# A change to a kernel

A Trainium2 kernel in Tile for eight cores. Each change is traced through the code before it is run; then its result is given, and at the end why.

## The inputs

From the reference program:

~~~python
kernel_name = 'mk_recurrent_d2_jaxref_r8_05c400'
~~~

The reference program's inputs, by name, type and shape, before any split over the cores:

~~~text
L0_attn_X: bfloat16 [4, 1024, 128]
L0_attn_W_qkv: bfloat16 [128, 3072]
L0_attn_W_out: bfloat16 [1024, 128]
L0_ffn_router_w: bfloat16 [8, 128]
L0_ffn_w_fc: bfloat16 [8, 512, 128]
L0_ffn_w_proj: bfloat16 [8, 128, 512]
L0_ffn_shared_fc: bfloat16 [512, 128]
L0_ffn_shared_proj: bfloat16 [128, 512]
L1_attn_dt: bfloat16 [64]
L1_attn_A: bfloat16 [64]
L1_attn_Bmat: bfloat16 [128, 64]
L1_attn_C: bfloat16 [64, 128]
L1_attn_D: bfloat16 [128]
L1_attn_norm_w: bfloat16 [128]
L1_ffn_w_gate: bfloat16 [352, 128]
L1_ffn_w_up: bfloat16 [352, 128]
L1_ffn_w_down: bfloat16 [128, 352]
~~~

## The kernel

This version passes the check below.

~~~python
import numpy as np
import concourse.bass as bass
from concourse import mybir
from concourse.masks import make_identity
F32 = mybir.dt.float32
F16 = mybir.dt.float16
BF = mybir.dt.bfloat16
U32 = mybir.dt.uint32
AL = mybir.AluOpType
AF = mybir.ActivationFunctionType
AX = mybir.AxisListType
H = 16
def input_shard_spec():
    return {"L0_attn_X": (("core_a", "core_b"), None, None)}
def kernel(tc, ins, outs):
    nc = tc.nc
    out = outs[0]
    V, A, P, T, S = nc.vector, nc.scalar, nc.gpsimd, nc.tensor, nc.sync
    msk = np.zeros((8, 64, 8), np.float32)
    for c in range(8):
        if c % 2 == 1:
            msk[c, :, c - 1] = 1.0
    msk_d = nc.inline_tensor(msk)
    row0 = np.zeros((128, 2), np.float32)
    row0[1:, 0] = 1.0
    row0[0, 1] = 1.0
    row0_d = nc.inline_tensor(row0)
    from contextlib import ExitStack
    es = ExitStack()
    with es:
        cst = es.enter_context(tc.sbuf_pool(name="cst", bufs=1))
        wk = es.enter_context(tc.sbuf_pool(name="wk", bufs=2))
        qk = es.enter_context(tc.sbuf_pool(name="qk", bufs=3))
        ps = es.enter_context(tc.psum_pool(name="ps", bufs=1))
        wm = ExitStack()
        w2 = wm.enter_context(tc.sbuf_pool(name="w2", bufs=2))
        BANK = dict(mp=0, sc=0, tp=2, av=3, big=4, sp=4, up=4, y0=4, tt=5, gu0=6, y1=6, gu1=0, ss=3)
        def big():
            return ps.tile([128, 2, 512], F32, name="big", bufs=2, offset=8192)
        def bank(tag, shape, dt, bufs=1):
            return ps.tile(shape, dt, name=tag, bufs=bufs, offset=BANK[tag] * 2048)
        X = ins["L0_attn_X"]
        x_all = cst.tile([128, 8, 128], BF, name="x_all")
        S.dma_start(out=x_all[:].rearrange("p (g i) d -> p g (i d)", i=2), in_=X[0, :, :].rearrange("(g p i) d -> p g (i d)", p=128, i=2))
        wqkv = w2.tile([128, 3072], BF, name="wqkv", bufs=1)
        A.dma_start(out=wqkv[:], in_=ins["L0_attn_W_qkv"][:, :])
        r01 = cst.tile([128, 2], F32, name="r01")
        S.dma_start(out=r01[:], in_=row0_d[:, :])
        rw = cst.tile([8, 128], BF, name="rw")
        S.dma_start(out=rw[:], in_=ins["L0_ffn_router_w"][:, :])
        wfc = w2.tile([128, 9, 4, 128], BF, name="wfc", bufs=1)
        wpj = w2.tile([128, 9, 512], BF, name="wpj", bufs=1)
        for e0 in (0, 4):
            S.dma_start(out=wfc[:, e0:e0 + 4], in_=ins["L0_ffn_w_fc"][e0:e0 + 4, :, :].rearrange("e (p c) d -> p e c d", c=4))
            S.dma_start(out=wpj[:, e0:e0 + 4, :], in_=ins["L0_ffn_w_proj"][e0:e0 + 4, :, :].rearrange("e p f -> p e f"))
        S.dma_start(out=wfc[:, 8], in_=ins["L0_ffn_shared_fc"][:, :].rearrange("(p c) d -> p c d", c=4))
        S.dma_start(out=wpj[:, 8, :], in_=ins["L0_ffn_shared_proj"][:, :])
        wg = cst.tile([128, 2, 3, 128], BF, name="wg")
        for i, n in enumerate(("L1_ffn_w_gate", "L1_ffn_w_up")):
            S.dma_start(out=wg[:, i, 0:2, :], in_=ins[n][0:256, :].rearrange("(c p) d -> p c d", p=128))
            S.dma_start(out=wg[0:96, i, 2, :], in_=ins[n][256:352, :])
        wd = cst.tile([128, 352], BF, name="wd")
        S.dma_start(out=wd[:], in_=ins["L1_ffn_w_down"][:, :])
        wout = cst.tile([128, 8, 128], BF, name="wout")
        S.dma_start(out=wout[:], in_=ins["L0_attn_W_out"][:, :].rearrange("(c p) d -> p c d", p=128))
        sdt = cst.tile([64, 2], BF, name="sdt")
        S.dma_start(out=sdt[:, 0:1], in_=ins["L1_attn_dt"][:].rearrange("(s o) -> s o", o=1))
        S.dma_start(out=sdt[:, 1:2], in_=ins["L1_attn_A"][:].rearrange("(s o) -> s o", o=1))
        dtb = cst.tile([128, 64], BF, name="dtb")
        S.dma_start(out=dtb[:], in_=ins["L1_attn_dt"][:].rearrange("(o s) -> o s", o=1).broadcast_to([128, 64]))
        bm = cst.tile([128, 64], BF, name="bm")
        S.dma_start(out=bm[:], in_=ins["L1_attn_Bmat"][:, :])
        cm = cst.tile([65, 128], BF, name="cm")
        S.dma_start(out=cm[0:64, :], in_=ins["L1_attn_C"][:, :])
        S.dma_start(out=cm[64:65, :], in_=ins["L1_attn_D"][:].rearrange("(o d) -> o d", o=1))
        nw = cst.tile([128, 1], BF, name="nw")
        S.dma_start(out=nw[:], in_=ins["L1_attn_norm_w"][:].rearrange("(d o) -> d o", o=1))
        pid = nc.partition_id()
        half = pid % 2
        mk = cst.tile([64, 8], F32, name="mk")
        S.dma_start(out=mk[:], in_=msk_d[bass.ds(pid, 1), :, :].rearrange("o p k -> (o p) k"))
        wz = cst.tile([128, 512], BF, name="wz")
        V.memset(wz[:], 0.0)
        wup = bank("av", [128, 512], F32)
        for i in range(14):
            T.matmul(wup[:], wz[:, 0:128], wz[:], start=True, stop=True)
        eps = cst.tile([128, 2], F32, name="eps")
        V.memset(eps[:, 0:1], 1e-5)
        V.memset(eps[:, 1:2], 1e-11)
        km = cst.tile([128, 1], F32, name="km")
        V.memset(km[:], -1.5 * 2.0**22)
        wu = cst.tile([128, 4], F32, name="wu")
        V.memset(wu[:], 1.0)
        A.activation(wu[:, 1:2], wu[:, 0:1], AF.Sqrt)
        idb = cst.tile([128, 128], BF, name="idb")
        make_identity(nc, idb[:])
        idh = cst.tile([128, 128], F16, name="idh")
        P.tensor_copy(idh[:], idb[:])
        mh = cst.tile([128, 8], F32, name="mh")
        P.memset(mh[:], -0.5)
        def rsqrt(dst, src, eps, n):
            if eps is not None:
                P.tensor_scalar(dst, src, eps, None, AL.add)
                src = dst
            P.tensor_tensor(dst, src, mh[:, 0:n], AL.pow)
        KM = 1.5 * 2.0**22
        def quant(dst, src, nb, tag, wk=wk, floor=1e-12, EA=V, EM=None, ES=V, act=False):
            n = nb * 16
            sv = src.rearrange("p (b k) -> p b k", k=16)
            am = wk.tile([128, nb], F32, name="q_am" + tag)
            V.tensor_reduce(am[:], sv, axis=AX.X, op=AL.max, apply_absolute_value=True)
            sc = wk.tile([128, nb], F32, name="q_sc" + tag)
            V.tensor_scalar(sc[:], am[:], 1.0 / 6.0, floor, AL.mult, AL.max)
            iv = wk.tile([128, nb], F32, name="q_iv" + tag)
            V.reciprocal(iv[:], sc[:])
            a = wk.tile([128, n], F32, name="q_a" + tag)
            av = a[:].rearrange("p (b k) -> p b k", k=16)
            EA.tensor_tensor(av, sv, iv[:].unsqueeze(2).broadcast_to([128, nb, 16]), AL.mult)
            e = wk.tile([128, n], U32, name="q_e" + tag)
            V.tensor_scalar(e[:], a[:].bitcast(U32), 0x7F800000, None, AL.bitwise_and)
            m = wk.tile([128, n], F32, name="q_m" + tag)
            if act:
                A.activation(m[:], e[:].bitcast(F32), AF.Relu, scale=KM, bias=km[:, 0:1])
            else:
                V.tensor_scalar(m[:], e[:].bitcast(F32), 1.0, KM, AL.max, AL.mult)
            t = wk.tile([128, n], F32, name="q_t" + tag)
            if act:
                V.scalar_tensor_tensor(t[:], m[:], KM, a[:], AL.add, AL.add)
                V.scalar_tensor_tensor(t[:], t[:], KM, m[:], AL.subtract, AL.subtract)
            else:
                ES.tensor_tensor(t[:], a[:], m[:], AL.add)
                ES.tensor_tensor(t[:], t[:], m[:], AL.subtract)
            return (EM or EA).tensor_tensor(dst.rearrange("p (b k) -> p b k", k=16), t[:].rearrange("p (b k) -> p b k", k=16), sc[:].unsqueeze(2).broadcast_to([128, nb, 16]), AL.mult)
        xn = w2.tile([128, 8, 128], F16, name="xn", bufs=1)
        xnT = cst.tile([128, 8, 128], F16, name="xnT")
        kT = cst.tile([128, 1024], F16, name="kT")
        Vx = cst.tile([128, 8, 16, 65], F16, name="Vx")
        GT = cst.tile([128, 16, 128], F16, name="GT")
        attn = cst.tile([128, 4, 1024], F16, name="attn")
        attnT = cst.tile([128, 8, 4, 128], F16, name="attnT")
        g0 = cst.tile([128, 4, 128], F32, name="g0")
        rT = cst.tile([128, 8], BF, name="rT")
        wgT = cst.tile([128, 2, 352], F16, name="wgT")
        wdT = cst.tile([128, 3, 128], BF, name="wdT")
        V.memset(Vx[:, :, :, 64], 1.0)
        for hf in range(2):
            mv = wk.tile([128, 4, 2], F32, name="mv%d" % hf)
            st = wk.tile([128, 4, 6], F32, name="st%d" % hf)
            for t in range(4):
                V.bn_stats(st[:, t, :], x_all[:, hf * 4 + t, :])
            for t in range(4):
                V.bn_aggr(mv[:, t, :], st[:, t, :])
            sd = wk.tile([128, 4], F32, name="sd%d" % hf)
            A.activation(sd[:], mv[:, :, 1], AF.Sqrt, bias=eps[:, 0:1])
            rs = wk.tile([128, 4], F32, name="rs%d" % hf)
            V.reciprocal(rs[:], sd[:])
            nm_ = wk.tile([128, 4], F32, name="nm%d" % hf)
            V.scalar_tensor_tensor(nm_[:], mv[:, :, 0], -1.0, rs[:], AL.mult, AL.mult)
            for t in range(4):
                k = hf * 4 + t
                if t < 3:
                    V.tensor_scalar(xn[:, k, :], x_all[:, k, :], mv[:, t, 0:1], rs[:, t:t + 1], AL.subtract, AL.mult)
                else:
                    A.activation(xn[:, k, :], x_all[:, k, :], AF.Identity, scale=rs[:, t:t + 1], bias=nm_[:, t:t + 1])
            tp = bank("mp", [128, 4, 128], F16, 2)
            for t in range(4):
                T.transpose(tp[:, t, :], xn[:, hf * 4 + t, :], idh[:])
            V.tensor_copy(xnT[:, hf * 4:hf * 4 + 4, :], tp[:])
        A.activation(wu[:, 2:3], xn[:, 7, 0:1], AF.Exp, scale=0.0)
        V.tensor_scalar(kT[:], xnT[:].rearrange("p t k -> p (t k)"), r01[:, 0:1], r01[:, 1:2], AL.mult, AL.add)
        xqT = cst.tile([128, 4, 128], F16, name="xqT")
        V.tensor_copy(xqT[:], xnT[:, bass.ds(half * 4, 4), :])
        xqn = w2.tile([128, 4, 128], F16, name="xqn", bufs=1)
        V.tensor_copy(xqn[:], xn[:, bass.ds(half * 4, 4), :])
        x_own = cst.tile([128, 4, 128], BF, name="x_own")
        P.tensor_copy(x_own[:], x_all[:, bass.ds(half * 4, 4), :])
        qrhs = xqT[:].rearrange("p t k -> p (t k)")
        wv3 = wqkv[:].rearrange("p (h d j) -> p j h d", d=64, j=3)
        wqT = w2.tile([128, 8, 128], BF, name="wqT", bufs=1)
        wkT = w2.tile([128, 8, 128], BF, name="wkT", bufs=1)
        gv = GT[:].rearrange("p (c two) i -> p two c i", two=2)
        for hb in range(2):
            for j, w in enumerate((wqT, wkT)):
                tq = bank("mp", [128, 4, 128], BF, 2)
                for i in range(4):
                    c = hb * 4 + i
                    T.transpose(tq[:, i, :], wv3[:, j, 2 * c:2 * c + 2, :].rearrange("p h d -> p (h d)"), idb[:])
                if j == 0:
                    A.mul(w[:, hb * 4:hb * 4 + 4, :], tq[:], 0.125)
                else:
                    V.tensor_copy(w[:, hb * 4:hb * 4 + 4, :], tq[:])
            gab = big()
            gq = gab[:].rearrange("p z (c i) -> p z c i", c=4)
            for i in range(4):
                c = hb * 4 + i
                T.matmul(gq[:, 0, i, :], wqT[0:64, c, :], wkT[0:64, c, :], start=True, stop=True)
                T.matmul(gq[:, 1, i, :], wqT[64:128, c, :], wkT[64:128, c, :], start=True, stop=True)
            g00 = wk.tile([128, 2, 4], F32, name="g00")
            V.tensor_copy(g00[:], gq[:, :, :, 0])
            for z in range(2):
                V.tensor_tensor(gv[:, z, hb * 4:hb * 4 + 4, :], gq[:, z], g00[:, z, :].unsqueeze(2).broadcast_to([128, 4, 128]), AL.subtract)
        tr = bank("tp", [128, 8], BF)
        T.transpose(tr[:], rw[:], idb[0:8, 0:8])
        V.tensor_copy(rT[:], tr[:])
        lg = bank("tp", [128, 4, 8], F32)
        for t in range(4):
            T.matmul(lg[:, t, :], xqT[:, t, :], rT[:], start=True, stop=True)
        l = wk.tile([128, 4, 8], F32, name="l")
        V.tensor_copy(l[:], lg[:])
        lm = wk.tile([128, 4, 8], F32, name="lm")
        for t in range(4):
            V.max(lm[:, t, :], l[:, t, :])
        ld = wk.tile([128, 4, 8], F32, name="ld")
        V.tensor_tensor(ld[:], l[:], lm[:, :, 0:1].broadcast_to([128, 4, 8]), AL.subtract)
        sel = wk.tile([128, 4, 8], F32, name="sel")
        V.tensor_tensor(sel[:], l[:], lm[:, :, 1:2].broadcast_to([128, 4, 8]), AL.is_ge)
        ex = wk.tile([128, 4, 8], F32, name="ex")
        A.activation(ex[:], ld[:], AF.Exp)
        eh = wk.tile([128, 4, 8], F32, name="eh")
        A.activation(eh[:], ld[:], AF.Exp, scale=0.5)
        rr = wk.tile([128, 4, 8], F32, name="rr")
        V.tensor_tensor(rr[:], eh[:], sel[:], AL.mult)
        zs = wk.tile([128, 4], F32, name="zs")
        V.tensor_reduce(zs[:], ex[:], axis=AX.X, op=AL.add)
        V.tensor_tensor(ex[:], ex[:], sel[:], AL.mult)
        z2 = wk.tile([128, 4], F32, name="z2")
        V.tensor_reduce(z2[:], ex[:], axis=AX.X, op=AL.add)
        zf = wk.tile([128, 4], F32, name="zf")
        V.tensor_scalar(zf[:], zs[:], 1e-9, None, AL.mult)
        V.tensor_tensor(z2[:], z2[:], zf[:], AL.max)
        rden = wk.tile([128, 4], F32, name="rden")
        rsqrt(rden[:], z2[:], None, 4)
        rw_ = wk.tile([128, 4, 8], F32, name="rw_")
        V.tensor_tensor(rw_[:], rr[:], rden[:].unsqueeze(2).broadcast_to([128, 4, 8]), AL.mult)
        def vproj(t):
            vp = big()
            for n in range(2):
                T.matmul(vp[:, n, :], xnT[:, t, :], wv3[:, 2, n * 8:(n + 1) * 8, :], start=True, stop=True)
            A.copy(Vx[:, t, :, 0:64], vp[:].rearrange("p n (h d) -> p (n h) d", d=64))
        qs, nms, avs, pTs = {}, {}, {}, {}
        last_mm = [None]
        def prep_q(s):
            g, h = divmod(s, H)
            qp = bank("tp", [128, 256], F32)
            T.matmul(qp[:], GT[:, h, :], xqT[:, g * 2:g * 2 + 2, :].rearrange("p t k -> p (t k)"), start=True, stop=True)
            qs[s] = qk.tile([128, 256], F16, name="qh", bufs=7)
            A.copy(qs[s][:], qp[:])
            nms[s] = qk.tile([128, 2], F16, name="nm", bufs=4)
        def maxpass1(s, i):
            m2 = qk.tile([128, 2], F32, name="m2")
            for n in range(2):
                mp = bank("mp", [128, 512], F32, 2)
                T.matmul(mp[:], qs[s][:, i * 128:(i + 1) * 128], kT[:, n * 512:(n + 1) * 512], start=True, stop=True)
                V.tensor_reduce(m2[:, n:n + 1], mp[:], axis=AX.X, op=AL.max)
            V.tensor_reduce(nms[s][:, i:i + 1], m2[:], axis=AX.X, op=AL.max, negate=True)
        def maxpass(s, i):
            mp = big()
            for n in range(2):
                T.matmul(mp[:, n, :], qs[s][:, i * 128:(i + 1) * 128], kT[:, n * 512:(n + 1) * 512], start=True, stop=True)
            return V.tensor_reduce(nms[s][:, i:i + 1], mp[:].rearrange("p n k -> p (n k)"), axis=AX.X, op=AL.max, negate=True)
        def maxfin(s):
            for i in range(2):
                S.dma_start(out=qs[s][0:1, i * 128:(i + 1) * 128], in_=nms[s][:, i:i + 1])
        def score(s, u):
            sc = bank("sc", [128, 2, 256], F32, 2)
            for i in range(2):
                kt = u * 2 + i
                last_mm[0] = T.matmul(sc[:, i, :], kT[:, kt * 128:(kt + 1) * 128], qs[s][:], start=True, stop=True)
            return A.activation(pTs[s][:, u * 2:u * 2 + 2, :], sc[:], AF.Exp)
        def avpass(s, i):
            if i == 0:
                avs[s] = bank("av", [128, 2, 65], F32)
            for kt in range(8):
                T.matmul(avs[s][:, i, :], pTs[s][:, kt, i * 128:(i + 1) * 128], Vx[:, kt, s % H, :], start=(kt == 0), stop=(kt == 7), skip_group_check=True)
        def avfin(s, eng=None):
            g, h = divmod(s, H)
            av = avs.pop(s)
            rc = qk.tile([128, 2], F32, name="rc")
            V.reciprocal(rc[:], av[:, :, 64])
            if eng is V or h % 2 == 0:
                V.tensor_tensor(attn[:, g * 2:g * 2 + 2, h * 64:(h + 1) * 64], av[:, :, 0:64], rc[:].unsqueeze(2).broadcast_to([128, 2, 64]), AL.mult)
            else:
                for i in range(2):
                    A.mul(attn[:, g * 2 + i, h * 64:(h + 1) * 64], av[:, i, 0:64], rc[:, i:i + 1])
            del pTs[s]
        def attn_T(g, c):
            ta = bank("tp", [128, 2, 128], F16)
            for i in range(2):
                T.transpose(ta[:, i, :], attn[:, g * 2 + i, c * 128:(c + 1) * 128], idh[:])
            A.copy(attnT[:, c, g * 2:g * 2 + 2], ta[:])
        y = bank("av", [128, 4, 128], F32)
        order = [8] + list(range(8))
        wts = {}
        def moe_w(e):
            tw = bank("tp", [128, 8, 128], BF)
            for c in range(4):
                T.transpose(tw[:, c, :], wfc[:, e, c, :], idb[:])
            for c in range(4):
                T.transpose(tw[:, 4 + c, :], wpj[:, e, :].rearrange("p (f c) -> p c f", c=4)[:, c, :], idb[:])
            w = w2.tile([128, 8, 128], BF, name="wT", bufs=3)
            V.tensor_copy(w[:], tw[:])
            rhs = qrhs
            if e < 8:
                xs = w2.tile([128, 4, 128], F16, name="xs")
                P.tensor_tensor(xs[:], xqn[:], rw_[:, :, e:e + 1].broadcast_to([128, 4, 128]), AL.mult)
                tx = bank("tp", [128, 4, 128], F16)
                for t in range(4):
                    T.transpose(tx[:, t, :], xs[:, t, :], idh[:])
                xsT = w2.tile([128, 4, 128], F16, name="xsT", bufs=3)
                V.tensor_copy(xsT[:], tx[:])
                rhs = xsT[:].rearrange("p t k -> p (t k)")
            wts[e] = (w, rhs)
        prep_q(0)
        prep_q(1)
        moe_w(order[0])
        vproj(0)
        for n, e in enumerate(order):
            if n < 8:
                moe_w(order[n + 1])
            w, rhs = wts.pop(e)
            hs = w2.tile([128, 4, 512], F16, name="hs")
            hq = w2.tile([128, 4, 512], F16, name="hq")
            for c2 in range(2):
                z = big()
                for i in range(2):
                    T.matmul(z[:, i, :], w[:, c2 * 2 + i, :], rhs, start=True, stop=True)
                sl = slice(c2 * 2, c2 * 2 + 2)
                A.activation(hs[:, sl, :], z[:], AF.Relu)
                V.tensor_tensor(hq[:, sl, :], hs[:, sl, :], hs[:, sl, :], AL.mult)
            if n < 7:
                vproj(n + 1)
            if n < 6:
                maxpass1(n // 2, n % 2)
                if n % 2 == 1:
                    maxfin(n // 2)
            if n in (2, 4):
                prep_q(n // 2 + 1)
            for c in range(4):
                for t in range(4):
                    T.matmul(y[:, t, :], hq[:, c, t * 128:(t + 1) * 128], w[:, 4 + c, :],
                             start=(n == 0 and c == 0 and t == 0), stop=(n == 8 and c == 3), skip_group_check=True)
        yf = w2.tile([128, 4, 128], F32, name="yf")
        V.tensor_scalar(yf[:], y[:], 0.5, None, AL.mult)
        th = w2.tile([128, 4, 128], F32, name="th")
        A.activation(th[:], yf[:], AF.Tanh)
        P.tensor_scalar(th[:], th[:], 1.0, None, AL.add)
        P.tensor_tensor(g0[:], th[:], yf[:], AL.mult)
        wm.close()
        pt = es.enter_context(tc.sbuf_pool(name="pt", bufs=3, reuse_waits="tile"))
        w4 = es.enter_context(tc.sbuf_pool(name="w4", bufs=1, reuse_waits="tile"))
        wgq = cst.tile([128, 2, 3, 128], F16, name="wgq")
        wdq = cst.tile([128, 384], BF, name="wdq")
        def consts(i):
            if i < 2:
                P.memset(wg[96:128, i, 2, :], 0.0)
                quant(wgq[:, i].rearrange("p c d -> p (c d)"), wg[:, i].rearrange("p c d -> p (c d)"), 24, "w", w4, EA=P, ES=P)
            else:
                P.memset(wdq[:, 352:384], 0.0)
                for t in range(4):
                    P.memset(hq2[t][:, 352:384], 0.0)
                quant(wdq[:, 0:352], wd[:], 22, "w", w4, EA=P, ES=P)
        def consts_T(i):
            if i < 2:
                tg = bank("tp", [128, 3, 128], F16)
                for c in range(3):
                    T.transpose(tg[:, c, :], wgq[:, i, c, :], idh[:])
                A.copy(wgT[:, i, :], tg[:].rearrange("p c d -> p (c d)")[:, 0:352])
                return
            td = bank("tp", [128, 3, 128], BF)
            for c in range(3):
                T.transpose(td[:, c, :], wdq[:, c * 128:(c + 1) * 128], idb[:])
            A.copy(wdT[:], td[:])
        hq2 = [cst.tile([128, 384], BF, name="hq2_%d" % t) for t in range(4)]
        nwf = cst.tile([128, 1], F32, name="nwf")
        bms = cst.tile([128, 64], F16, name="bms")
        sf = cst.tile([64, 4], F32, name="sf")
        ab = cst.tile([64, 512], F32, name="ab")
        ap = cst.tile([64, 512], F32, name="ap")
        zz = cst.tile([64, 512], F32, name="zz")
        xst = cst.tile([65, 512], F16, name="xst")
        aph = cst.tile([64, 512], F16, name="aph")
        cs0 = cst.tile([64, 128], F16, name="cs0")
        def ssm_consts():
            P.tensor_copy(nwf[:], nw[:])
            dtf = cst.tile([128, 64], F32, name="dtf")
            A.activation(dtf[:], dtb[:], AF.Tanh, scale=0.5)
            P.tensor_scalar(dtf[:], dtf[:], 0.5, 0.5, AL.mult, AL.add)
            P.tensor_tensor(dtf[:], dtf[:], bm[:], AL.mult)
            P.tensor_scalar(bms[:], dtf[:], nwf[:], None, AL.mult)
            A.activation(sf[:, 0:1], sdt[:, 0:1], AF.Tanh, scale=0.5)
            P.tensor_scalar(sf[:, 0:1], sf[:, 0:1], 0.5, 0.5, AL.mult, AL.add)
            A.activation(sf[:, 1:2], sdt[:, 1:2], AF.Abs)
            P.tensor_tensor(sf[:, 2:3], sf[:, 0:1], sf[:, 1:2], AL.mult)
            A.activation(sf[:, 3:4], sf[:, 2:3], AF.Exp, scale=-1.0)
            P.memset(ab[:], 1.0)
            P.tensor_scalar(ab[:], ab[:], sf[:, 3:4], None, AL.mult)
            P.memset(zz[:], 0.0)
            P.memset(xst[64:65, :], 1.0)
            V.tensor_tensor_scan(ap[:], ab[:], zz[:], 1.0, AL.mult, AL.add)
            P.tensor_copy(aph[:], ap[:])
        x2 = cst.tile([128, 4, 128], F32, name="x2")
        xn2 = cst.tile([128, 4, 128], F32, name="xn2")
        un = w4.tile([128, 4, 128], F16, name="un")
        uT = w4.tile([128, 2, 128, 2], F16, name="uT")
        xq = w4.tile([128, 4, 128], F16, name="xq")
        xq2T = w4.tile([128, 4, 128], F16, name="xq2T")
        stt = cst.tile([64, 512], F32, name="stt")
        gt = cst.tile([128, 4, 128], F32, name="gt")
        mvA = wk.tile([128, 2, 2], F32, name="mvA", bufs=1)
        rsA = wk.tile([128, 2, 2], F32, name="rsA", bufs=1)
        def wout_mm(sp, g, cs):
            for c in cs:
                for i in range(2):
                    T.matmul(sp[:, i, :], attnT[:, c, g * 2 + i, :], wout[:, c, :], start=(c == 0 and i == 0), stop=(c == 7), skip_group_check=True)
        def stats(ts, mv):
            st = wk.tile([128, 2, 6], F32, name="stb")
            for i in range(2):
                V.bn_stats(st[:, i, :], x2[:, ts.start + i, :])
            for i in range(2):
                V.bn_aggr(mv[:, i, :], st[:, i, :])
        def scan(g, up):
            sl = slice(g * 256, g * 256 + 256)
            V.tensor_tensor_scan(stt[:, sl], ab[:, sl], up[:], 0.0 if g == 0 else stt[:, 255:256], AL.mult, AL.add)
            A.copy(xst[0:64, sl], stt[:, sl])
        ga = slice(0, 2)
        hA = {}
        def a_wout():
            sp = bank("tp", [128, 2, 128], F32)
            wout_mm(sp, 0, range(8))
            V.tensor_tensor(x2[:, ga, :], sp[:], g0[:, ga, :], AL.mult)
            P.tensor_tensor(x2[:, ga, :], x2[:, ga, :], x_own[:, ga, :], AL.add)
        def a_ln():
            stats(ga, mvA)
            P.tensor_scalar(rsA[:, 0, :], mvA[:, :, 1], 1e-5, None, AL.add)
            P.tensor_scalar(rsA[:, 1, :], mvA[:, :, 1], 1.0 + 1e-6, 1e-11, AL.mult, AL.add)
            P.tensor_tensor(rsA[:].rearrange("p a b -> p (a b)"), rsA[:].rearrange("p a b -> p (a b)"), mh[:, 0:4], AL.pow)
            for i in range(2):
                P.tensor_scalar(xn2[:, i, :], x2[:, i, :], mvA[:, i, 0:1], rsA[:, 0, i:i + 1], AL.subtract, AL.mult)
            for i in range(2):
                P.tensor_scalar(un[:, i, :], x2[:, i, :], mvA[:, i, 0:1], rsA[:, 1, i:i + 1], AL.subtract, AL.mult)
        def a_ssm():
            tu = bank("tp", [128, 2, 128], F16)
            for i in range(2):
                T.transpose(tu[:, i, :], un[:, i, :], idh[:])
            A.copy(uT[:, 0].rearrange("p k t -> p t k"), tu[:])
        def a_ssm2():
            up = bank("tp", [64, 256], F32)
            T.matmul(up[:], bms[:], uT[:, 0].rearrange("p k t -> p (k t)"), start=True, stop=True)
            scan(0, up)
        def a_xq():
            quant(xq[:, ga, :].rearrange("p t d -> p (t d)"), xn2[:, ga, :].rearrange("p t d -> p (t d)"), 16, "a", w4, EA=P, ES=P)
        def a_xqT():
            tq2 = bank("tp", [128, 2, 128], F16)
            for i in range(2):
                T.transpose(tq2[:, i, :], xq[:, i, :], idh[:])
            A.copy(xq2T[:, ga, :], tq2[:])
        def a_gate(t):
            gp = bank("tp", [128, 352], F32)
            T.matmul(gp[:], xq2T[:, t, :], wgT[:, 0, :], start=True, stop=True)
            hA[t] = [wk.tile([128, 352], F32, name=n + "A") for n in ("th", "gs", "us")]
            A.activation(hA[t][0][:], gp[:], AF.Tanh, scale=0.5)
            A.mul(hA[t][1][:], gp[:], 0.5)
            P.tensor_scalar(hA[t][0][:], hA[t][0][:], 1.0, None, AL.add)
            P.tensor_tensor(hA[t][0][:], hA[t][0][:], hA[t][1][:], AL.mult)
        def a_up(t):
            gp = bank("tp", [128, 352], F32)
            T.matmul(gp[:], xq2T[:, t, :], wgT[:, 1, :], start=True, stop=True)
            A.copy(hA[t][2][:], gp[:])
            P.tensor_tensor(hA[t][0][:], hA[t][0][:], hA[t][2][:], AL.mult)
        def a_hq(t):
            quant(hq2[t][:, 0:352], hA[t][0][:], 22, "a", w4, EA=P, ES=P)
        def a_hT(t):
            th3 = bank("tp", [128, 3, 128], BF)
            for c in range(3):
                T.transpose(th3[:, c, :], hq2[t][:, c * 128:(c + 1) * 128], idb[:])
            hT = wk.tile([128, 3, 128], BF, name="hT")
            A.copy(hT[:], th3[:])
            hA[t] = hT
        def a_y(t):
            yp = bank("tp", [128, 128], F32)
            for c in range(3):
                T.matmul(yp[:], hA[t][:, c, :], wdT[:, c, :], start=(c == 0), stop=(c == 2))
            th = wk.tile([128, 128], F32, name="thy")
            A.activation(th[:], yp[:], AF.Tanh, scale=0.5)
            A.mul(gt[:, t, :], yp[:], 0.5)
            P.tensor_scalar(th[:], th[:], 1.0, None, AL.add)
            P.tensor_tensor(gt[:, t, :], gt[:, t, :], th[:], AL.mult)
        tailA = {17: [a_wout, a_ln], 18: [a_xq], 20: [a_ssm], 21: [a_ssm2, a_xqT], 22: [lambda: a_gate(0), lambda: a_up(0)],
                 23: [lambda: a_gate(1), lambda: a_up(1), lambda: a_hq(0)], 24: [lambda: a_hq(1)],
                 27: [lambda: a_hT(0)], 28: [lambda: a_y(0), lambda: a_hT(1)], 29: [lambda: a_y(1)]}
        NS = 2 * H
        for s_ in range(NS):
            pTs[s_] = pt.tile([128, 8, 256], BF, name="pT")
            last_exp = score(s_, 0)
            if s_ > 0:
                avpass(s_ - 1, 0)
            if s_ + 4 < NS:
                prep_q(s_ + 4)
            last_exp = score(s_, 1)
            if s_ > 0:
                avpass(s_ - 1, 1)
                avfin(s_ - 1)
            if s_ + 3 < NS:
                last_max = maxpass(s_ + 3, 0)
            last_exp = score(s_, 2)
            if s_ + 3 < NS:
                last_max = maxpass(s_ + 3, 1)
            last_exp = score(s_, 3)
            if s_ + 3 < NS:
                maxfin(s_ + 3)
            if s_ >= 2 and s_ % 2 == 0:
                attn_T((s_ - 2) // H, ((s_ - 2) % H) // 2)
            if s_ in (3, 5, 7, 9):
                with tc.issue_after(last_exp.ins), tc.issue_after(last_max.ins):
                    if s_ == 3:
                        ssm_consts()
                    else:
                        consts((s_ - 5) // 2)
            if s_ in (9, 11, 13):
                consts_T((s_ - 9) // 2)
            for f in tailA.get(s_, ()):
                with tc.issue_after(last_exp.ins), tc.issue_after(last_mm[0].ins):
                    f()
        A.activation(wu[:, 3:4], pTs[NS - 1][:, 7, 255:256], AF.Sqrt, scale=0.0, bias=eps[:, 0:1])
        gb = slice(2, 4)
        sp = bank("sp", [128, 2, 128], F32)
        wout_mm(sp, 1, range(7))
        avpass(NS - 1, 0)
        avpass(NS - 1, 1)
        avfin(NS - 1, V)
        attn_T(1, 7)
        wout_mm(sp, 1, [7])
        V.tensor_tensor(x2[:, gb, :], sp[:], g0[:, gb, :], AL.mult)
        V.tensor_tensor(x2[:, gb, :], x2[:, gb, :], x_own[:, gb, :], AL.add)
        mv = wk.tile([128, 2, 2], F32, name="mvb")
        stats(gb, mv)
        sd = wk.tile([128, 2, 2], F32, name="sdb")
        A.activation(sd[:, 0, :], mv[:, :, 1], AF.Sqrt, bias=eps[:, 0:1])
        A.activation(sd[:, 1, :], mv[:, :, 1], AF.Sqrt, scale=1.0 + 1e-6, bias=eps[:, 1:2])
        A.activation(wu[:, 3:4], sd[:, 1, 1:2], AF.Silu, scale=0.0)
        rs = wk.tile([128, 2, 2], F32, name="rsb")
        V.reciprocal(rs[:], sd[:])
        for i in range(2):
            V.tensor_scalar(xn2[:, 2 + i, :], x2[:, 2 + i, :], mv[:, i, 0:1], rs[:, 0, i:i + 1], AL.subtract, AL.mult)
        for i in range(2):
            P.tensor_scalar(un[:, 2 + i, :], x2[:, 2 + i, :], mv[:, i, 0:1], rs[:, 1, i:i + 1], AL.subtract, AL.mult)
        qx = quant(xq[:, gb, :].rearrange("p t d -> p (t d)"), xn2[:, gb, :].rearrange("p t d -> p (t d)"), 16, "x")
        tq2 = bank("tt", [128, 2, 128], F16)
        for i in range(2):
            T.transpose(tq2[:, i, :], xq[:, 2 + i, :], idh[:])
        A.copy(xq2T[:, gb, :], tq2[:])
        tu = bank("tp", [128, 2, 128], F16)
        for i in range(2):
            T.transpose(tu[:, i, :], un[:, 2 + i, :], idh[:])
        A.copy(uT[:, 1].rearrange("p k t -> p t k"), tu[:])
        up = bank("up", [64, 256], F32)
        T.matmul(up[:], bms[:], uT[:, 1].rearrange("p k t -> p (k t)"), start=True, stop=True)
        stl = cst.tile([64, 1], F32, name="stl")
        with tc.issue_after(qx.ins):
            scan(1, up)
            V.tensor_copy(stl[:], stt[:, 511:512])
        sall = cst.tile([64, 8, 1], F32, name="sall")
        with tc.collective(replica_groups=[list(range(8))], shared_outs=[sall[:]], sems=1) as cc:
            (recv,) = cc.sems
            inc = cc.remote_dma_broadcast_einops(sall[:], stl[:], remote_sem=recv, repeat="R p f -> S p R f")
            cc.wait_inc(recv, inc, acquire=[sall[:]])
        mine = [cst.tile([128, 2, 128], BF, name="mine%d" % i) for i in range(2)]
        every = [cst.tile([128, 8, 256], BF, name="every%d" % i) for i in range(2)]
        def fin(g):
            ts = slice(g * 2, g * 2 + 2)
            V.tensor_tensor(gt[:, ts, :], ss[:, ts, :], gt[:, ts, :], AL.mult)
            return V.tensor_tensor(mine[g][:], gt[:, ts, :], x2[:, ts, :], AL.add)
        hhs = []
        for i in range(2):
            gu = bank("gu%d" % i, [128, 2, 512], F32)
            T.matmul(gu[:, 0, 0:352], xq2T[:, 2 + i, :], wgT[:, 0, :], start=True, stop=True)
            T.matmul(gu[:, 1, 0:352], xq2T[:, 2 + i, :], wgT[:, 1, :], start=True, stop=True)
            sg = wk.tile([128, 352], F32, name="sg")
            A.activation(sg[:], gu[:, 0, 0:352], AF.Silu)
            hh = wk.tile([128, 352], F32, name="hh")
            last = V.tensor_tensor(hh[:], sg[:], gu[:, 1, 0:352], AL.mult)
            hhs.append(hh)
        q0 = quant(hq2[2][:, 0:352], hhs[0][:], 22, "h", EM=P, act=True)
        q1 = quant(hq2[3][:, 0:352], hhs[1][:], 22, "h", EA=P, EM=V, act=True)
        ss = bank("ss", [128, 4, 128], F32)
        sm_ = wk.tile([64, 8], F32, name="sm_")
        s0 = wk.tile([64, 1], F32, name="s0")
        with tc.high_priority():
            with tc.issue_after(last.ins):
                V.tensor_tensor(sm_[:], sall[:].rearrange("p r o -> p (r o)"), mk[:], AL.mult)
                V.tensor_reduce(s0[:], sm_[:], axis=AX.X, op=AL.add)
                V.tensor_scalar(cs0[:], cm[0:64, :], s0[:], None, AL.mult)
            for g in range(2):
                for i in range(2):
                    sl = slice(g * 256, g * 256 + 256)
                    T.matmul(ss[:, g * 2 + i, :], xst[:, sl].rearrange("p (k t) -> p t k", t=2)[:, i, :], cm[:], start=True, stop=False)
                    T.matmul(ss[:, g * 2 + i, :], aph[:, sl].rearrange("p (k t) -> p t k", t=2)[:, i, :], cs0[:], start=False, stop=True)
            with tc.issue_after(last.ins):
                fin(0)
        for i in range(2):
            th3 = bank("tt" if i else "tp", [128, 3, 128], BF)
            for c in range(3):
                T.transpose(th3[:, c, :], hq2[2 + i][:, c * 128:(c + 1) * 128], idb[:])
            hT = wk.tile([128, 3, 128], BF, name="hT")
            A.copy(hT[:], th3[:])
            y2 = bank("y%d" % i, [128, 128], F32)
            for c in range(3):
                T.matmul(y2[:], hT[:, c, :], wdT[:, c, :], start=(c == 0), stop=(c == 2))
            A.activation(gt[:, 2 + i, :], y2[:], AF.Silu)
        fin(1)
        ov = out[:, :, :].flatten().rearrange("(r g p f) -> p g r f", r=8, g=2, p=128)
        parts = [(0, 0, 128), (1, 0, 64), (1, 64, 128)]
        with tc.collective(replica_groups=[list(range(8))], shared_outs=[every[0][:], every[1][:]], sems=3) as cc:
            incs = []
            for k, (g, p0, p1) in enumerate(parts):
                incs.append(cc.remote_dma_broadcast_einops(every[g][p0:p1], mine[g][p0:p1].rearrange("p t d -> p (t d)"), remote_sem=cc.sems[k], repeat="R p f -> S p R f"))
            for k, (g, p0, p1) in enumerate(parts):
                cc.wait_inc(cc.sems[k], incs[k], acquire=[every[g][p0:p1]])
        for k, (g, p0, p1) in enumerate(parts):
            (A if k == 1 else S).dma_start(out=ov[p0:p1, g], in_=every[g][p0:p1])
~~~

## The check

Each version is built for the chip and then run in the instruction-level simulator with its race detector on. The run must end, and the outputs must be finite and agree with the reference within bounds. A version can fail by a data race, a semaphore race, a deadlock, NaN or inf, wrong values, a read of memory that it has not written, or a refusal by the build. The simulator fills memory that was never written with NaN and refuses most reads of bytes that still belong to an earlier tile. Tile gives a tile its slot at its first write; tiles of one tag take their slots in the order in which the code first writes them, while other ready work may be reordered; a deadlock over slots is found when the kernel is built.

## Change 1, to the kernel above

~~~diff
--- before.py
+++ after.py
@@ -11,7 +11,12 @@
 AX = mybir.AxisListType
 H = 16
 def input_shard_spec():
-    return {"L0_attn_X": (("core_a", "core_b"), None, None)}
+    chip = ("core_a", "core_b", "hbm")
+    return {
+        "L0_attn_X": (("core_a", "core_b"), None, None),
+        "L0_ffn_w_fc": (chip, None, None),
+        "L0_ffn_w_proj": (chip, None, None),
+    }
 def kernel(tc, ins, outs):
     nc = tc.nc
     out = outs[0]
@@ -42,43 +47,43 @@
         X = ins["L0_attn_X"]
         x_all = cst.tile([128, 8, 128], BF, name="x_all")
         S.dma_start(out=x_all[:].rearrange("p (g i) d -> p g (i d)", i=2), in_=X[0, :, :].rearrange("(g p i) d -> p g (i d)", p=128, i=2))
+        wfc = w2.tile([128, 2, 4, 128], BF, name="wfc", bufs=1)
+        wpj = w2.tile([128, 2, 512], BF, name="wpj", bufs=1)
+        S.dma_start(out=wfc[:, 0], in_=ins["L0_ffn_w_fc"][0, :, :].rearrange("(p c) d -> p c d", c=4))
+        S.dma_start(out=wpj[:, 0, :], in_=ins["L0_ffn_w_proj"][0, :, :])
         wqkv = w2.tile([128, 3072], BF, name="wqkv", bufs=1)
         A.dma_start(out=wqkv[:], in_=ins["L0_attn_W_qkv"][:, :])
         r01 = cst.tile([128, 2], F32, name="r01")
         S.dma_start(out=r01[:], in_=row0_d[:, :])
         rw = cst.tile([8, 128], BF, name="rw")
         S.dma_start(out=rw[:], in_=ins["L0_ffn_router_w"][:, :])
-        wfc = w2.tile([128, 9, 4, 128], BF, name="wfc", bufs=1)
-        wpj = w2.tile([128, 9, 512], BF, name="wpj", bufs=1)
-        for e0 in (0, 4):
-            S.dma_start(out=wfc[:, e0:e0 + 4], in_=ins["L0_ffn_w_fc"][e0:e0 + 4, :, :].rearrange("e (p c) d -> p e c d", c=4))
-            S.dma_start(out=wpj[:, e0:e0 + 4, :], in_=ins["L0_ffn_w_proj"][e0:e0 + 4, :, :].rearrange("e p f -> p e f"))
-        S.dma_start(out=wfc[:, 8], in_=ins["L0_ffn_shared_fc"][:, :].rearrange("(p c) d -> p c d", c=4))
-        S.dma_start(out=wpj[:, 8, :], in_=ins["L0_ffn_shared_proj"][:, :])
+        S.dma_start(out=wfc[:, 1], in_=ins["L0_ffn_shared_fc"][:, :].rearrange("(p c) d -> p c d", c=4))
+        S.dma_start(out=wpj[:, 1, :], in_=ins["L0_ffn_shared_proj"][:, :])
         wg = cst.tile([128, 2, 3, 128], BF, name="wg")
-        for i, n in enumerate(("L1_ffn_w_gate", "L1_ffn_w_up")):
-            S.dma_start(out=wg[:, i, 0:2, :], in_=ins[n][0:256, :].rearrange("(c p) d -> p c d", p=128))
-            S.dma_start(out=wg[0:96, i, 2, :], in_=ins[n][256:352, :])
         wd = cst.tile([128, 352], BF, name="wd")
-        S.dma_start(out=wd[:], in_=ins["L1_ffn_w_down"][:, :])
         wout = cst.tile([128, 8, 128], BF, name="wout")
-        S.dma_start(out=wout[:], in_=ins["L0_attn_W_out"][:, :].rearrange("(c p) d -> p c d", p=128))
         sdt = cst.tile([64, 2], BF, name="sdt")
-        S.dma_start(out=sdt[:, 0:1], in_=ins["L1_attn_dt"][:].rearrange("(s o) -> s o", o=1))
-        S.dma_start(out=sdt[:, 1:2], in_=ins["L1_attn_A"][:].rearrange("(s o) -> s o", o=1))
         dtb = cst.tile([128, 64], BF, name="dtb")
-        S.dma_start(out=dtb[:], in_=ins["L1_attn_dt"][:].rearrange("(o s) -> o s", o=1).broadcast_to([128, 64]))
         bm = cst.tile([128, 64], BF, name="bm")
-        S.dma_start(out=bm[:], in_=ins["L1_attn_Bmat"][:, :])
         cm = cst.tile([65, 128], BF, name="cm")
-        S.dma_start(out=cm[0:64, :], in_=ins["L1_attn_C"][:, :])
-        S.dma_start(out=cm[64:65, :], in_=ins["L1_attn_D"][:].rearrange("(o d) -> o d", o=1))
         nw = cst.tile([128, 1], BF, name="nw")
-        S.dma_start(out=nw[:], in_=ins["L1_attn_norm_w"][:].rearrange("(d o) -> d o", o=1))
+        mk = cst.tile([64, 8], F32, name="mk")
+        def late_loads():
+            for i, n in enumerate(("L1_ffn_w_gate", "L1_ffn_w_up")):
+                S.dma_start(out=wg[:, i, 0:2, :], in_=ins[n][0:256, :].rearrange("(c p) d -> p c d", p=128))
+                S.dma_start(out=wg[0:96, i, 2, :], in_=ins[n][256:352, :])
+            S.dma_start(out=wd[:], in_=ins["L1_ffn_w_down"][:, :])
+            S.dma_start(out=wout[:], in_=ins["L0_attn_W_out"][:, :].rearrange("(c p) d -> p c d", p=128))
+            S.dma_start(out=sdt[:, 0:1], in_=ins["L1_attn_dt"][:].rearrange("(s o) -> s o", o=1))
+            S.dma_start(out=sdt[:, 1:2], in_=ins["L1_attn_A"][:].rearrange("(s o) -> s o", o=1))
+            S.dma_start(out=dtb[:], in_=ins["L1_attn_dt"][:].rearrange("(o s) -> o s", o=1).broadcast_to([128, 64]))
+            S.dma_start(out=bm[:], in_=ins["L1_attn_Bmat"][:, :])
+            S.dma_start(out=cm[0:64, :], in_=ins["L1_attn_C"][:, :])
+            S.dma_start(out=cm[64:65, :], in_=ins["L1_attn_D"][:].rearrange("(o d) -> o d", o=1))
+            S.dma_start(out=nw[:], in_=ins["L1_attn_norm_w"][:].rearrange("(d o) -> d o", o=1))
+            S.dma_start(out=mk[:], in_=msk_d[bass.ds(pid, 1), :, :].rearrange("o p k -> (o p) k"))
         pid = nc.partition_id()
         half = pid % 2
-        mk = cst.tile([64, 8], F32, name="mk")
-        S.dma_start(out=mk[:], in_=msk_d[bass.ds(pid, 1), :, :].rearrange("o p k -> (o p) k"))
         wz = cst.tile([128, 512], BF, name="wz")
         V.memset(wz[:], 0.0)
         wup = bank("av", [128, 512], F32)
@@ -143,6 +148,35 @@
         wgT = cst.tile([128, 2, 352], F16, name="wgT")
         wdT = cst.tile([128, 3, 128], BF, name="wdT")
         V.memset(Vx[:, :, :, 64], 1.0)
+        wall = w2.tile([128, 8, 8, 128], BF, name="wall", bufs=1)
+        wmine = w2.tile([128, 8, 128], BF, name="wmine", bufs=1)
+        wsh = w2.tile([128, 8, 128], BF, name="wsh", bufs=1)
+        def turn(k, w):
+            tw = big()[:].rearrange("p a b -> p (a b)").bitcast(BF).rearrange("p (c d) -> p c d", d=128)
+            for c in range(4):
+                T.transpose(tw[:, c, :], wfc[:, k, c, :], idb[:])
+            for c in range(4):
+                T.transpose(tw[:, 4 + c, :], wpj[:, k, :].rearrange("p (f c) -> p c f", c=4)[:, c, :], idb[:])
+            A.copy(w[:, 0:4, :], tw[:, 0:4, :])
+            A.copy(w[:, 4:8, :], tw[:, 4:8, :])
+        wv3 = wqkv[:].rearrange("p (h d j) -> p j h d", d=64, j=3)
+        gmine = w2.tile([128, 2, 128], F16, name="gmine", bufs=1)
+        def g_own():
+            wo = w2.tile([128, 2, 128], BF, name="wo", bufs=1)
+            P.tensor_copy(wo[:], wqkv[:, bass.ds(pid * 384, 384)].rearrange("p (x j) -> p j x", j=3)[:, 0:2, :])
+            tq = bank("tp", [128, 2, 128], BF)
+            for j in range(2):
+                T.transpose(tq[:, j, :], wo[:, j, :], idb[:])
+            wT2 = w2.tile([128, 2, 128], BF, name="wT2", bufs=1)
+            A.mul(wT2[:, 0, :], tq[:, 0, :], 0.125)
+            A.copy(wT2[:, 1, :], tq[:, 1, :])
+            gq = bank("tp", [128, 2, 128], F32)
+            for z in range(2):
+                T.matmul(gq[:, z, :], wT2[z * 64:z * 64 + 64, 0, :], wT2[z * 64:z * 64 + 64, 1, :], start=True, stop=True)
+            g00 = wk.tile([128, 2], F32, name="g00")
+            V.tensor_copy(g00[:], gq[:, :, 0])
+            V.tensor_tensor(gmine[:], gq[:], g00[:].unsqueeze(2).broadcast_to([128, 2, 128]), AL.subtract)
+        turn(0, wmine)
         for hf in range(2):
             mv = wk.tile([128, 4, 2], F32, name="mv%d" % hf)
             st = wk.tile([128, 4, 6], F32, name="st%d" % hf)
@@ -170,35 +204,16 @@
         V.tensor_scalar(kT[:], xnT[:].rearrange("p t k -> p (t k)"), r01[:, 0:1], r01[:, 1:2], AL.mult, AL.add)
         xqT = cst.tile([128, 4, 128], F16, name="xqT")
         V.tensor_copy(xqT[:], xnT[:, bass.ds(half * 4, 4), :])
-        xqn = w2.tile([128, 4, 128], F16, name="xqn", bufs=1)
-        V.tensor_copy(xqn[:], xn[:, bass.ds(half * 4, 4), :])
         x_own = cst.tile([128, 4, 128], BF, name="x_own")
         P.tensor_copy(x_own[:], x_all[:, bass.ds(half * 4, 4), :])
         qrhs = xqT[:].rearrange("p t k -> p (t k)")
-        wv3 = wqkv[:].rearrange("p (h d j) -> p j h d", d=64, j=3)
-        wqT = w2.tile([128, 8, 128], BF, name="wqT", bufs=1)
-        wkT = w2.tile([128, 8, 128], BF, name="wkT", bufs=1)
-        gv = GT[:].rearrange("p (c two) i -> p two c i", two=2)
-        for hb in range(2):
-            for j, w in enumerate((wqT, wkT)):
-                tq = bank("mp", [128, 4, 128], BF, 2)
-                for i in range(4):
-                    c = hb * 4 + i
-                    T.transpose(tq[:, i, :], wv3[:, j, 2 * c:2 * c + 2, :].rearrange("p h d -> p (h d)"), idb[:])
-                if j == 0:
-                    A.mul(w[:, hb * 4:hb * 4 + 4, :], tq[:], 0.125)
-                else:
-                    V.tensor_copy(w[:, hb * 4:hb * 4 + 4, :], tq[:])
-            gab = big()
-            gq = gab[:].rearrange("p z (c i) -> p z c i", c=4)
-            for i in range(4):
-                c = hb * 4 + i
-                T.matmul(gq[:, 0, i, :], wqT[0:64, c, :], wkT[0:64, c, :], start=True, stop=True)
-                T.matmul(gq[:, 1, i, :], wqT[64:128, c, :], wkT[64:128, c, :], start=True, stop=True)
-            g00 = wk.tile([128, 2, 4], F32, name="g00")
-            V.tensor_copy(g00[:], gq[:, :, :, 0])
-            for z in range(2):
-                V.tensor_tensor(gv[:, z, hb * 4:hb * 4 + 4, :], gq[:, z], g00[:, z, :].unsqueeze(2).broadcast_to([128, 4, 128]), AL.subtract)
+        g_own()
+        with tc.collective(replica_groups=[list(range(8))], shared_outs=[wall[:], GT[:]], sems=2) as cc:
+            i0 = cc.remote_dma_broadcast_einops(wall[:].rearrange("p r c d -> p r (c d)"), wmine[:].rearrange("p c d -> p (c d)"), remote_sem=cc.sems[0], repeat="R p f -> S p R f")
+            i1 = cc.remote_dma_broadcast_einops(GT[:].rearrange("p (r z) i -> p r (z i)", z=2), gmine[:].rearrange("p z i -> p (z i)"), remote_sem=cc.sems[1], repeat="R p f -> S p R f")
+            cc.wait_inc(cc.sems[0], i0, acquire=[wall[:]])
+            cc.wait_inc(cc.sems[1], i1, acquire=[GT[:]])
+        turn(1, wsh)
         tr = bank("tp", [128, 8], BF)
         T.transpose(tr[:], rw[:], idb[0:8, 0:8])
         V.tensor_copy(rT[:], tr[:])
@@ -230,13 +245,23 @@
         V.tensor_tensor(z2[:], z2[:], zf[:], AL.max)
         rden = wk.tile([128, 4], F32, name="rden")
         rsqrt(rden[:], z2[:], None, 4)
-        rw_ = wk.tile([128, 4, 8], F32, name="rw_")
-        V.tensor_tensor(rw_[:], rr[:], rden[:].unsqueeze(2).broadcast_to([128, 4, 8]), AL.mult)
+        rw_ = wk.tile([128, 8, 4], F16, name="rw_")
+        V.tensor_tensor(rw_[:].rearrange("p e t -> p t e"), rr[:], rden[:].unsqueeze(2).broadcast_to([128, 4, 8]), AL.mult)
+        tr2 = bank("tp", [32, 128], F16)
+        T.transpose(tr2[:], rw_[:].rearrange("p e t -> p (e t)"), idh[:])
+        rwT = wk.tile([32, 128], F16, name="rwT")
+        V.tensor_copy(rwT[:], tr2[:])
+        rd = nc.dram_tensor("rw_rows", (8, 512), F16, kind="Internal")
+        S.dma_start(out=rd[:, :].rearrange("e (t p) -> (e t) p", p=128), in_=rwT[:])
+        R = w2.tile([128, 8, 512], F16, name="R", bufs=1)
+        for e0 in range(0, 8, 2):
+            S.dma_start(out=R[:, e0:e0 + 2, :].rearrange("p e k -> p (e k)"), in_=rd[e0:e0 + 2, :].rearrange("(o e) k -> o (e k)", o=1).broadcast_to([128, 1024]))
+        late_loads()
         def vproj(t):
             vp = big()
             for n in range(2):
                 T.matmul(vp[:, n, :], xnT[:, t, :], wv3[:, 2, n * 8:(n + 1) * 8, :], start=True, stop=True)
-            A.copy(Vx[:, t, :, 0:64], vp[:].rearrange("p n (h d) -> p (n h) d", d=64))
+            V.tensor_copy(Vx[:, t, :, 0:64], vp[:].rearrange("p n (h d) -> p (n h) d", d=64)) if t % 2 else A.copy(Vx[:, t, :, 0:64], vp[:].rearrange("p n (h d) -> p (n h) d", d=64))
         qs, nms, avs, pTs = {}, {}, {}, {}
         last_mm = [None]
         def prep_q(s):
@@ -291,32 +316,19 @@
         y = bank("av", [128, 4, 128], F32)
         order = [8] + list(range(8))
         wts = {}
-        def moe_w(e):
-            tw = bank("tp", [128, 8, 128], BF)
-            for c in range(4):
-                T.transpose(tw[:, c, :], wfc[:, e, c, :], idb[:])
-            for c in range(4):
-                T.transpose(tw[:, 4 + c, :], wpj[:, e, :].rearrange("p (f c) -> p c f", c=4)[:, c, :], idb[:])
-            w = w2.tile([128, 8, 128], BF, name="wT", bufs=3)
-            V.tensor_copy(w[:], tw[:])
-            rhs = qrhs
-            if e < 8:
-                xs = w2.tile([128, 4, 128], F16, name="xs")
-                P.tensor_tensor(xs[:], xqn[:], rw_[:, :, e:e + 1].broadcast_to([128, 4, 128]), AL.mult)
-                tx = bank("tp", [128, 4, 128], F16)
-                for t in range(4):
-                    T.transpose(tx[:, t, :], xs[:, t, :], idh[:])
-                xsT = w2.tile([128, 4, 128], F16, name="xsT", bufs=3)
-                V.tensor_copy(xsT[:], tx[:])
-                rhs = xsT[:].rearrange("p t k -> p (t k)")
-            wts[e] = (w, rhs)
-        prep_q(0)
-        prep_q(1)
-        moe_w(order[0])
+        def moe_x(e):
+            if e == 8:
+                wts[e] = (wsh, qrhs)
+                return
+            xsT = w2.tile([128, 512], F16, name="xsT", bufs=3)
+            P.tensor_tensor(xsT[:], qrhs, R[:, e, :], AL.mult)
+            wts[e] = (wall[:, e], xsT[:])
         vproj(0)
+        vproj(1)
+        moe_x(order[0])
         for n, e in enumerate(order):
             if n < 8:
-                moe_w(order[n + 1])
+                moe_x(order[n + 1])
             w, rhs = wts.pop(e)
             hs = w2.tile([128, 4, 512], F16, name="hs")
             hq = w2.tile([128, 4, 512], F16, name="hq")
@@ -327,14 +339,18 @@
                 sl = slice(c2 * 2, c2 * 2 + 2)
                 A.activation(hs[:, sl, :], z[:], AF.Relu)
                 V.tensor_tensor(hq[:, sl, :], hs[:, sl, :], hs[:, sl, :], AL.mult)
-            if n < 7:
-                vproj(n + 1)
-            if n < 6:
-                maxpass1(n // 2, n % 2)
+            if n < 3:
+                vproj(2 * n + 2)
+                vproj(2 * n + 3)
+            if n == 1:
+                prep_q(0)
+                prep_q(1)
+            if n in (4, 5):
+                prep_q(n - 2)
+            if 2 <= n < 8:
+                maxpass1((n - 2) // 2, n % 2)
                 if n % 2 == 1:
-                    maxfin(n // 2)
-            if n in (2, 4):
-                prep_q(n // 2 + 1)
+                    maxfin((n - 2) // 2)
             for c in range(4):
                 for t in range(4):
                     T.matmul(y[:, t, :], hq[:, c, t * 128:(t + 1) * 128], w[:, 4 + c, :],
~~~

### Trace

1. The diff, in order.
 - `input_shard_spec`: `L0_ffn_w_fc` and `L0_ffn_w_proj` are split on axis 0 over three axes.
 - Loads: `wfc`/`wpj` shrink from 9 to 2 entries, and most constants move into `late_loads()`.
 - New tiles `wall`, `wmine`, `wsh`, `gmine`; new helpers `turn` (PSUM tag `big`, banks 4-7) and `g_own` (tag `tp`, bank 2, twice).
 - The `wqT`/`wkT`/`gab` block goes. A collective with two semaphores fills `wall` and `GT`.
 - `rw_` becomes F16 [128,8,4], transposed in `tp`, sent to DRAM `rw_rows`, and broadcast back into `R`.
 - `moe_w` becomes `moe_x`; `vproj`, `prep_q` and `maxpass1` are rescheduled.

2. Sharding. Does entry 0 on core `pid` hold expert `pid`? X splits over (core_a, core_b), `half = pid % 2` picks the sequence half, and the output is ordered by `r=8`. This fits pid = 4a + 2b + hbm, the order of `chip`. The shard is [1,512,128], so `[0, :, :]` with `(p c) d`, c=4 gives [128,4,128], as `wfc[:, 0]` needs. The projection gives [128,512]. Indices fit.

3. `turn`. `big()` is [128,2,512] F32, so 1024 words become 2048 BF elements, viewed as 16 groups of 128. Groups 0 to 7 take 8*256 = 2048 bytes, exactly the first bank of the pair. Transposes write BF from BF, with unit step and even runs. All eight use full 128-row operands, one row tile. `idb` was written by `make_identity` earlier. `A.copy` reads PSUM and writes SBUF. Entry order 0-3 fc, 4-7 proj matches the later `w[:, c2 * 2 + i, :]` and `w[:, 4 + c, :]`. Closed.

4. `g_own`, input side. `wqkv[:, bass.ds(pid * 384, 384)]` with `(x j)`, j=3: a head pair takes 2*64*3 = 384 columns, so pid 0 takes 0..383 and pid 7 takes 2688..3071, the last of 3072. `[:, 0:2, :]` keeps q and k. GpSimd reads and writes SBUF only. `tq` is [128,2,128] BF, 512 bytes of bank 2; `wT2` is written in both halves by ScalarE before the matmuls.

5. `g_own`, output side. `gq = bank("tp", [128, 2, 128], F32)` takes 2*128*4 = 1024 bytes, all in bank 2. The loop runs twice.
 - z=0: `T.matmul(gq[:, 0, :], wT2[0:64, 0, :], wT2[0:64, 1, :], ...)`, contraction rows 0-63, writing bank 2 bytes 0-511 on all 128 partitions.
 - z=1: rows 64-127, writing bank 2 bytes 512-1023 on all 128 partitions.
 Do these two count as accesses to one bank from different row tiles? Their operands start at partitions 0 and 64, and the row position follows from the operands' start partition, so they are row tiles 0 and 64. The Trainium skill's PSUM page says that different row tiles cannot access the same bank at the same time, that software must order them, and that such writes were measured to raise the collision error at four or more fp32 columns. Here there are 128 columns.

6. Does any line order the pair? Both are TensorE instructions issued one after the other, with no instruction between them. The Trainium skill's TensorE page says matmuls on distinct row groups run concurrently, about 4 ns apart in start, while completions stay in program order. Completion order does not keep their writes apart in time. Tile gives two TensorE instructions queue order only, which is enough except across row tiles. No semaphore or manual dependency stands between z=0 and z=1. The finding holds.

7. Did the old block have the same pattern? It wrote `gq[:, 0, i, :]` and `gq[:, 1, i, :]` of a [128,2,512] F32 tile. Each z spans 2048 bytes, one whole bank, so rows 0-63 and rows 64-127 went to different banks. The removed layout kept the row tiles apart; the new one packs them together. The fault is new with this change and runs on every core.

8. The collective. `wall` as `p r (c d)` is [128,8,1024] against `wmine` [128,1024]; `GT` as `p r (z i)` is [128,8,256] against `gmine` [128,256]. Head 2r+z lands at GT index 2r+z, as `GT[:, h, :]` reads it. Both `wait_inc` calls acquire their buffers before readers. Could the sources be overwritten? `wmine` and `gmine` live in `w2`, whose space is reused after `wm.close()`; how the send's completion is tracked is not printed, so this is left open.

9. The router rows. `tr2` [32,128] holds row e*4+t; `rd` viewed `(e t) p` puts slot t, partition p of expert e at column t*128+p; `R[:, e, :]` then matches `qrhs` order (t k). All eight experts are written by e0 = 0,2,4,6. The DRAM write and its reads both go through `rd`, a plain `nc.dram_tensor`; whether their order is tracked is not shown in the printed lines. Issue on the same queue alone would not order them, by the Trainium skill's DMA page.

10. Schedule. `vproj` 0,1 come first, then n=0: 2,3; n=1: 4,5; n=2: 6,7, all eight. `prep_q` 0,1 come at n=1, 2 at n=4, 3 at n=5. `maxpass1` for n=2..7 gives s=0,0,1,1,2,2 with i=0,1 alternating, each after its `prep_q`. `late_loads()` is called after `pid` is bound and before the first use of `wg`, `nw` or `mk`. The MoE body keeps y's single start at n=0. Space falls or grows little: `wall` and `R` take 24 KiB, while the old `wfc`, `wpj`, `wqT`, `wkT` and `wT` free about 24 KiB.

11. Weighing. Shapes, indices and slots agree. The certain fault is the pair in `g_own`: row tiles 0 and 64 writing bank 2 with nothing between them, on every schedule and early in the run. The DRAM round trip is only a possible second fault of the same class. The forecast is a PSUM bank conflict reported as a data race.

Verdict before the run: it fails with a data race (chance of passing: 17 in 100).

### Result

The version failed with a data race.

~~~text
concourse.bass_interp.WorkerRaceCondition: Worker process crashed during simulation: 1 (exit code 1), 2 (exit code 1), 3 (exit code 1), 4 (exit code 1), 5 (exit code 1), 6 (exit code 1), 7 (exit code 1), 8 (exit code 1)
Worker 1 raised bass_rust.PsumBankConflict: PSUM bank conflict (core 0): PE WRITE(tp_268) and the earlier PE WRITE(tp_268) both use PSUM bank 2, partitions 0-31, and nothing orders them: the earlier instruction is PE instruction #86 and engine PE is only synchronized with PE instructions through #66. PSUM collision: two Tensor Engine matmuls from different row tiles (stationary operands at SBUF partitions 0 and 64, tiling mode 64x128) write the same PSUM bank quadrant (partitions 0-127 and 0-127) without ordering. The PE array runs different row tiles of one tiling mode concurrently; on trn2 t [cut]
Prior Instruction I-269 :  PE Matmult wait:S[Activation_88]>=10 out=[dt.float32@tp_268_set:[[256, 128], [1, 128]]] in=[dt.bfloat16@wT2_265_set+128:[[256, 64], [1, 128]], dt.bfloat16@wT2_265_set:[[256, 64], [1, 128]]] start_tensor_calc=True stop_tensor_calc=True tile_size=(64, 128) tile_position=(0, 0) ldweights=False  layer=timed_kernel
Current Instruction I-270 :  PE Matmult out=[dt.float32@tp_268_set+128:[[256, 128], [1, 128]]] in=[dt.bfloat16@wT2_265_set+16512:[[256, 64], [1, 128]], dt.bfloat16@wT2_265_set+16384:[[256, 64], [1, 128]]] start_tensor_calc=True stop_tensor_calc=True tile_size=(64, 128) tile_position=(64, 0) ldweights=False  update:S[PE_88]+=2 layer=timed_kernel
Prior Instruction Traceback:
File "kernel.py", line 210, in kernel
g_own()
File "kernel.py", line 175, in g_own
T.matmul(gq[:, z, :], wT2[z * 64:z * 64 + 64, 0, :], wT2[z * 64:z * 64 + 64, 1, :], start=True, stop=True)
~~~

## Trying a fix

Steps 5 and 6 found this fault: tp_268 is `gq` in `g_own`, and I-269 and I-270 are its z=0 and z=1 matmuls, from row tiles 0 and 64, both into bank 2. The repair takes `gq` from `big()`, giving each z its own bank.

~~~diff
--- before.py
+++ after.py
@@ -171,10 +171,10 @@
             A.mul(wT2[:, 0, :], tq[:, 0, :], 0.125)
             A.copy(wT2[:, 1, :], tq[:, 1, :])
-            gq = bank("tp", [128, 2, 128], F32)
+            gq = big()[:, :, 0:128]
             for z in range(2):
                 T.matmul(gq[:, z, :], wT2[z * 64:z * 64 + 64, 0, :], wT2[z * 64:z * 64 + 64, 1, :], start=True, stop=True)
             g00 = wk.tile([128, 2], F32, name="g00")
             V.tensor_copy(g00[:], gq[:, :, 0])
-            V.tensor_tensor(gmine[:], gq[:], g00[:].unsqueeze(2).broadcast_to([128, 2, 128]), AL.subtract)
+            V.tensor_tensor(gmine[:], gq, g00[:].unsqueeze(2).broadcast_to([128, 2, 128]), AL.subtract)
         turn(0, wmine)
         for hf in range(2):
~~~

Each z now starts 2048 bytes apart, so the row tiles write two banks of one `big` slot, as in the removed block. Both readers of `gq` finish before the slot is reused, and no space is added. The main remaining risk is a fault hidden so far, in the DRAM round trip through `rw_rows` or in the new collective. The odds still favour a pass. Chance of passing: 77 in 100.

The patched version passed the check.

The run confirms the separate banks: the conflict is gone and no other fault shows; the patched version was not run on a chip. The patch cures the fault and adds no explicit order between the two matmuls. It keeps the whole change and gives up only the compact placement in bank 2: `gq` now takes one of the two `big` slots, which `turn` and `vproj` also use. No other printed place needs the same mend.

## Why change 1 failed

Different row tiles of one tiling mode may not write one quadrant of a PSUM bank at once, and software must keep them apart; the message and the Trainium skill's PSUM page both say so. Before the change the `[128, 2, 512]` tile from `big()` protected these lines, with one bank per z.

The hazard holds on a chip too: the Trainium skill reports error 1004 measured for such pairs at four or more fp32 columns, and here there are 128.

The trace in hindsight. Steps 5 to 7 decided it, and they hold. So do the recounts of step 4, 2688 to 3071 for pid 7, and of step 10, 24 KiB added for `wall` and `R` against 24,576 bytes freed.

Step 2 inferred the shard order. Steps 8 and 9 left open the `w2` reuse behind the sends and the `rd` round trip. The patched version keeps all three unchanged and passed, so the detector objected to none and the values fit. The possible second fault of step 9 brought no report.

To carry over. When a change repacks matmul outputs into a smaller PSUM tile, list for each bank and quadrant the start partitions of the operands that feed it. Two TensorE writes from different row tiles of one tiling mode, here 0 and 64, must not go unordered into one quadrant of a bank; separate banks are the cure used here.
